# Per-tile completion semaphores for the scattered rows, and a bound on row transfers in flight on the GpSimd queue

A Trainium2 kernel in raw Bass, reviewed for correctness before it was run.

## The reference

~~~python
import numpy as np
import jax
import jax.numpy as jnp
def _softmax(x, axis=-1):
    return jax.nn.softmax(x, axis=axis)
def _gelu(x):
    return jax.nn.gelu(x, approximate=True)
def _silu(x):
    return jax.nn.silu(x)
def _sigmoid(x):
    return jax.nn.sigmoid(x)
def _layernorm(x, axis=-1, eps=1e-05):
    m = jnp.mean(x, axis=axis, keepdims=True)
    v = jnp.var(x, axis=axis, keepdims=True)
    return (x - m) / jnp.sqrt(v + eps)
def _scatter_add(tgt, idx, src, axis=0):
    return tgt.at[idx].add(src)
def _segment_sum(src, seg, n):
    return jax.ops.segment_sum(src, seg, n)
kernel_name = 'mk_metaformer_d1_conv_nchw256_r2_adef15'
def setup_inputs(seed: int=0):
    np.random.seed(seed)
    _w = jnp.asarray
    def _rec_inputs():
        import jax
        import jax.numpy as jnp
        _gk = jax.random.key(seed)
        x = -0.0003929 + 0.9999 * jax.random.normal(jax.random.fold_in(_gk, 1), (16, 128, 32, 32), jnp.float32)
        return x
    x = _rec_inputs()
    def _L0_conv_setup():
        import jax, jax.numpy as jnp
        import numpy as np
        HEADS = 4
        HEAD_DIM = 32
        DIM = 128
        HIDDEN = HEADS * HEAD_DIM
        SCALE = HEAD_DIM ** (-0.5)
        def rmsnorm(x, g):
            inv = jax.lax.rsqrt(jnp.sum(x * x, axis=1, keepdims=True) + 1e-12)
            return x * inv * (g * x.shape[1] ** 0.5)[None, :, None, None]
        key = jax.random.key(seed)
        k1, k2, k3 = jax.random.split(key, 3)
        b, H, W = (16, 32, 32)
        x = jax.random.normal(k1, (b, DIM, H, W), dtype=jnp.float32)
        W_qkv = jax.random.normal(k2, (3 * HIDDEN, DIM), dtype=jnp.float32) * DIM ** (-0.5)
        W_out = jax.random.normal(k3, (DIM, HIDDEN), dtype=jnp.float32) * HIDDEN ** (-0.5)
        b_out = jnp.zeros((DIM,), dtype=jnp.float32)
        g_norm = jnp.ones((DIM,), dtype=jnp.float32)
        g_out = jnp.ones((DIM,), dtype=jnp.float32)
        return {'x': x, 'W_qkv': W_qkv, 'W_out': W_out, 'b_out': b_out, 'g_norm': g_norm, 'g_out': g_out}
    _L0_conv_all = _L0_conv_setup()
    _L0_conv_in = {k: v for k, v in _L0_conv_all.items() if k in ('W_qkv', 'W_out', 'b_out', 'g_norm', 'g_out')}
    del _L0_conv_all
    def _L0_ffn_setup():
        import jax, jax.numpy as jnp
        import numpy as np
        B, T, D, H, E = (16, 2048, 128, 256, 8)
        key = jax.random.key(seed)
        ks = jax.random.split(key, 5)
        x = jax.random.normal(ks[0], (B, T, D), dtype=jnp.float32)
        gate_w = jax.random.normal(ks[1], (D, E), dtype=jnp.float32) * 0.02
        gate_b = jnp.zeros((E,), dtype=jnp.float32)
        W1 = jax.random.normal(ks[2], (E, D, H), dtype=jnp.float32) * 0.02
        b1 = jnp.zeros((E, H), dtype=jnp.float32)
        W2 = jax.random.normal(ks[3], (E, H, D), dtype=jnp.float32) * 0.02
        b2 = jnp.zeros((E, D), dtype=jnp.float32)
        return {'x': x, 'gate_w': gate_w, 'gate_b': gate_b, 'W1': W1, 'b1': b1, 'W2': W2, 'b2': b2}
    _L0_ffn_all = _L0_ffn_setup()
    _L0_ffn_in = {k: v for k, v in _L0_ffn_all.items() if k in ('gate_w', 'gate_b', 'W1', 'b1', 'W2', 'b2')}
    del _L0_ffn_all
    return {'x': x, 'L0_conv_W_qkv': _L0_conv_in['W_qkv'], 'L0_conv_W_out': _L0_conv_in['W_out'], 'L0_conv_b_out': _L0_conv_in['b_out'], 'L0_conv_g_norm': _L0_conv_in['g_norm'], 'L0_conv_g_out': _L0_conv_in['g_out'], 'L0_ffn_gate_w': _L0_ffn_in['gate_w'], 'L0_ffn_gate_b': _L0_ffn_in['gate_b'], 'L0_ffn_W1': _L0_ffn_in['W1'], 'L0_ffn_b1': _L0_ffn_in['b1'], 'L0_ffn_W2': _L0_ffn_in['W2'], 'L0_ffn_b2': _L0_ffn_in['b2']}
def reference(x, L0_conv_W_qkv, L0_conv_W_out, L0_conv_b_out, L0_conv_g_norm, L0_conv_g_out, L0_ffn_gate_w, L0_ffn_gate_b, L0_ffn_W1, L0_ffn_b1, L0_ffn_W2, L0_ffn_b2):
    import jax
    import jax.numpy as jnp
    def _L0_conv_ref(x, W_qkv, W_out, b_out, g_norm, g_out):
        import jax, jax.numpy as jnp
        import numpy as np
        HEADS = 4
        HEAD_DIM = 32
        DIM = 128
        HIDDEN = HEADS * HEAD_DIM
        SCALE = HEAD_DIM ** (-0.5)
        def rmsnorm(x, g):
            inv = jax.lax.rsqrt(jnp.sum(x * x, axis=1, keepdims=True) + 1e-12)
            return x * inv * (g * x.shape[1] ** 0.5)[None, :, None, None]
        b, c, H, W = x.shape
        n = H * W
        xn = rmsnorm(x, g_norm)
        qkv = jnp.einsum('bchw,oc->bohw', xn, W_qkv)
        qkv = qkv.reshape(b, 3, HEADS, HEAD_DIM, n)
        q, k, v = (qkv[:, 0], qkv[:, 1], qkv[:, 2])
        q = jax.nn.softmax(q, axis=-2)
        k = jax.nn.softmax(k, axis=-1)
        context = jnp.einsum('bhdn,bhen->bhde', k, v)
        out = jnp.einsum('bhde,bhdn->bhen', context, q) * SCALE
        out = out.reshape(b, HIDDEN, H, W)
        out = jnp.einsum('bchw,oc->bohw', out, W_out) + b_out[None, :, None, None]
        return rmsnorm(out, g_out)
    def _L0_ffn_ref(x, gate_w, gate_b, W1, b1, W2, b2):
        import jax, jax.numpy as jnp
        import numpy as np
        B, T, D, H, E = (16, 2048, 128, 256, 8)
        Bb, Tt, Dd = x.shape
        Ee = gate_w.shape[1]
        xf = x.reshape(-1, Dd)
        N = xf.shape[0]
        logits = xf @ gate_w + gate_b
        probs = jax.nn.softmax(logits, axis=-1)
        top2_vals, top2_idx = jax.lax.top_k(probs, 2)
        cw = jnp.zeros((N, Ee), dtype=xf.dtype).at[jnp.arange(N)[:, None], top2_idx].add(top2_vals)
        def step(acc, params):
            w1, bb1, w2, bb2, we = params
            h = jax.nn.gelu(xf @ w1 + bb1, approximate=False)
            y = h @ w2 + bb2
            return (acc + we[:, None] * y, None)
        out, _ = jax.lax.scan(step, jnp.zeros_like(xf), (W1, b1, W2, b2, cw.T))
        return out.reshape(Bb, Tt, Dd)
    def _gn(v, G=32, eps=1e-05):
        B_, C_, H_, W_ = v.shape
        g = v.reshape(B_, G, C_ // G, H_, W_)
        m = jnp.mean(g, axis=(2, 3, 4), keepdims=True)
        s = jnp.var(g, axis=(2, 3, 4), keepdims=True)
        return ((g - m) / jnp.sqrt(s + eps)).reshape(v.shape)
    def _ln_c(v, eps=1e-06):
        m = jnp.mean(v, axis=1, keepdims=True)
        s = jnp.var(v, axis=1, keepdims=True)
        return (v - m) / jnp.sqrt(s + eps)
    def _ln_t(v, eps=1e-05):
        m = jnp.mean(v, axis=-1, keepdims=True)
        s = jnp.var(v, axis=-1, keepdims=True)
        return (v - m) / jnp.sqrt(s + eps)
    def _to_tokens(v):
        B_, C_, H_, W_ = v.shape
        return v.reshape(B_, C_, H_ * W_).transpose(0, 2, 1)
    def _from_tokens(t, like):
        B_, C_, H_, W_ = like.shape
        return t.transpose(0, 2, 1).reshape(B_, C_, H_, W_)
    x = x + _L0_conv_ref(_ln_c(x), L0_conv_W_qkv, L0_conv_W_out, L0_conv_b_out, L0_conv_g_norm, L0_conv_g_out)
    t = _to_tokens(x)
    t = t + _L0_ffn_ref(_ln_t(t), L0_ffn_gate_w, L0_ffn_gate_b, L0_ffn_W1, L0_ffn_b1, L0_ffn_W2, L0_ffn_b2)
    x = _from_tokens(t, x)
    return x
_drawn_inputs = setup_inputs
def setup_inputs(seed=0):
    import zlib
    import numpy as np
    out = dict(_drawn_inputs(seed))
    spreads = {'L0_conv_b_out': (0.0, 0.1),
     'L0_conv_g_norm': (1.0, 0.6),
     'L0_conv_g_out': (1.0, 0.2),
     'L0_ffn_gate_b': (0.0, 0.616),
     'L0_ffn_b1': (0.0, 0.8),
     'L0_ffn_b2': (0.0, 0.515)}
    factors = {'L0_ffn_gate_w': 4.05, 'L0_ffn_W1': 8.0, 'L0_ffn_W2': 8.0}
    for name, (base, spread) in spreads.items():
        noise = np.random.default_rng([zlib.crc32(name.encode()), seed]).standard_normal(out[name].shape)
        drawn = base * np.exp(spread * noise) if base else spread * noise
        out[name] = jnp.asarray(drawn.astype(out[name].dtype))
    for name, factor in factors.items():
        out[name] = (out[name] * factor).astype(out[name].dtype)
    return out
~~~

## The kernel before

This version passed the check below.

Parts that the change does not touch are left out, as marked.

~~~python
from contextlib import ExitStack
import concourse.bass as bass
from concourse import mybir
ALU = mybir.AluOpType
ACT = mybir.ActivationFunctionType
X_AXIS = mybir.AxisListType.X
F32 = mybir.dt.float32
BF16 = mybir.dt.bfloat16
I32 = mybir.dt.int32
P = 128
BATCH, CH, TOK = 16, 128, 1024
TILES = TOK // P
HALF = TOK // 2
HT = HALF // P
HEADS, HEAD_DIM = 4, 32
EXPERTS, HIDDEN = 8, 256
KT = HIDDEN // P
LN_C_EPS, LN_T_EPS, RMS_EPS = 1e-6, 1e-5, 1e-12
GROUPS = (2,) * 8
MAX_GROUP = max(GROUPS)
FIRST = tuple(sum(GROUPS[:g]) for g in range(len(GROUPS)))
ROWS = 256
SUB = ROWS // P
BLOCKS = tuple(2 * TOK * size // ROWS + EXPERTS - 1 for size in GROUPS)
BLOCK0 = tuple(sum(BLOCKS[:g]) for g in range(len(GROUPS)))
MAX_BLOCKS, ALL_BLOCKS = max(BLOCKS), sum(BLOCKS)
MOST = MAX_GROUP * TOK // ROWS
CAP = MAX_GROUP * TOK + ROWS
REGION = EXPERTS * CAP + (EXPERTS - 1) * ROWS
WROW = 2 * HIDDEN + KT + CH + 2
B1_COL, B2_COL = 2 * HIDDEN, 2 * HIDDEN + KT
Q_COL, K_COL, V_COL = EXPERTS, EXPERTS + P, EXPERTS + 2 * P
QKV = V_COL + P
WIDE = P + EXPERTS
F_TILES = ((0, 1, 2), (3, 4, 5), (6, 7))
RING = 6
VALUES = 4
OUT_BUFS = 2
X1_RING, XF_RING, BACK_RING, YG_RING, OUT_RING = 8, 2, 3, 16, 4
PERIOD = 42
PACE = tuple((0.6, 0.6, 0.6, 0.8)[n] if n < 4 else 1.0 for n in range(BATCH))
START = tuple(int(4 * sum(PERIOD * PACE[m] for m in range(n))) / 4 for n in range(BATCH))
PE_SLOT = {"X0": 0.5, "X1": 2.25, "Q0": 15, "Q1": 16.25, "Q2": 17, "Q3": 19, "Q4": 20.25, "Q5": 21.5, "Q6": 22.25,
           "Q7": 23, "KT": 27, "KB": 30.75, "C": 37, "T0": 39, "CT": 40.75, "T1": 41.25, "M": 43.75, "F0": 46, "F1": 46.75,
           "F2": 48, "count": 86}
BANK_OF = {"X0": 2, "X1": 3, "Q0": 3, "Q1": 0, "Q2": 1, "Q3": 2, "Q4": 3, "Q5": 0, "Q6": 1, "Q7": 2, "KT": 0, "KB": 1,
           "C": 0, "T0": 1, "T1": 3, "CT": 0, "M": 0, "F0": 0, "F1": 1, "F2": 2, "count": 1, "Y0": 2, "Y1": 3}
ACT_SLOT = {"x_tok0": 1, "x_tok1": 3.75, "qkv": 15.75, "exp_q": 34, "exp_k": 34.25, "q_ch0": 40.75, "ctx_t": 41.75,
            "q_ch1": 42.25, "square0": 46.75, "square1": 48.5, "square2": 49, "exp": 76.5}
DVE_SLOT = {"bn1_0": 4.75, "bn1_1": 5.75, "stats1": 5.75, "inverse": 11.5, "gx": 24.25, "k_part": 24, "q_max": 26.75,
            "q_shift": 28, "k_max": 29, "k_shift": 31.5, "q_sum": 36, "q_norm": 36.75, "ctx": 39.75, "mix": 45.5,
            "norm0": 54, "norm1": 55, "norm2": 56, "x1": 58, "bn2_0": 59.5, "bn2_1": 60.75, "stats2": 62.25,
            "logits": 67, "scores": 72.25, "xf0": 77.75, "xf1": 79.25, "pick": 83, "place": 87.5, "table": 89}
POOL_SLOT = {"r1": 8.25, "rms": 51, "r2": 64.25, "send": 91}
SEND_STEP = FETCH_STEP = 1.25
LOAD_X = -12
UP, DOWN = 5.25, 10.5
XT, GELU, TAKE_Y = 1, 1.5, 1.5
BLOCK_AFTER, FETCH_AFTER, FETCH_PHASE = 3, 13, 28
SCALE, ADD, JOIN = 4, 6, 8.25
def at(n, slot):
    return START[n] + round(4 * PACE[n] * slot) / 4
def group_of(n):
    return max(g for g in range(len(GROUPS)) if FIRST[g] <= n)
def group_of_block(q):
    return max(g for g in range(len(GROUPS)) if BLOCK0[g] <= q)
def start_slot(g):
    last = FIRST[g] + GROUPS[g] - 1
    ready = at(last, POOL_SLOT["send"]) + 2 * TILES * SEND_STEP + BLOCK_AFTER
    return ready if g == 0 else max(ready, start_slot(g - 1) + PERIOD * GROUPS[g - 1])
def block_slot(q):
    g = group_of_block(q)
    return start_slot(g) + int(4 * PERIOD * GROUPS[g] * (q - BLOCK0[g]) / BLOCKS[g]) / 4
def fetch_slot(n):
    g = group_of(n)
    done = start_slot(g) + PERIOD * GROUPS[g] + FETCH_AFTER
    phase = START[BATCH - 1] + FETCH_PHASE
    turn = phase + PERIOD * -((phase - done) // PERIOD)
    if n > FIRST[g]:
        return fetch_slot(n - 1) + PERIOD
    return turn if g == 0 else max(turn, fetch_slot(n - 1) + PERIOD)
BLOCK_SLOT = [block_slot(q) for q in range(ALL_BLOCKS)]
FETCH_SLOT = [[fetch_slot(n) + FETCH_STEP * i for i in range(2 * TILES)] for n in range(BATCH)]
ADD_SLOT = [[FETCH_SLOT[n][2 * HT * (h + 1) - 1] + ADD for h in range(2)] for n in range(BATCH)]
JOIN_SLOT = [[FETCH_SLOT[n][2 * HT * (h + 1) - 1] + JOIN for h in range(2)] for n in range(BATCH)]
END = max(FETCH_SLOT[BATCH - 1]) + 40
def bank_order():
    names = list(PE_SLOT) + ["Y0", "Y1"]
    uses = [(at(n, PE_SLOT[name]), n, names.index(name), name) for n in range(BATCH) for name in PE_SLOT]
    uses += [(JOIN_SLOT[n][h], n, names.index(f"Y{h}"), f"Y{h}") for n in range(BATCH) for h in range(2)]
    return [(n, name) for _, n, _, name in sorted(uses)]
def wait(eng, sem, value):
    if value > 0:
        eng.wait_ge(sem, value)
def uses_before(q, r):
    return (q - r + RING - 1) // RING
def build(nc, x, w_qkv, w_out, b_out, g_norm, g_out, gate_w, gate_b, w1, b1, w2, b2, out):
    x_dram = x.rearrange("b c h w -> (b c) (h w)")
    out_dram = out.rearrange("b c h w -> (b c) (h w)")
    rows_in = [nc.dram_tensor(f"rows_in{i}", [REGION, CH], F32, kind="Internal").ap() for i in range(2)]
    rows_out = [nc.dram_tensor(f"rows_out{i}", [MAX_BLOCKS * ROWS, CH], F32, kind="Internal").ap() for i in range(OUT_BUFS)]
    experts = nc.dram_tensor("experts", [EXPERTS * P, WROW], F32, kind="Internal").ap()
    with ExitStack() as ctx:
        def sb(name, shape, dt=F32):
            return ctx.enter_context(nc.sbuf_tensor(name, shape, dt))
        def sem(name):
            return ctx.enter_context(nc.semaphore(name))
        ab = ctx.enter_context(nc.psum_tensor("ab", [P, 4, HALF], F32))
        h_ps = ctx.enter_context(nc.psum_tensor("h_ps", [P, 2, HALF], F32))
        t_ps = ctx.enter_context(nc.psum_tensor("t_ps", [P, HALF], F32))
        y_ps = ctx.enter_context(nc.psum_tensor("y_ps", [P, HALF], F32))
# ... lines 112 to 172 left out
        r2 = sb("r2", [P, TILES])
        xf_tok = sb("xf_tok", [P, XF_RING, TILES, CH])
        gate = sb("gate", [P, 6, TILES, EXPERTS])
        gate_stat = sb("gate_stat", [P, 6, TILES])
# ... lines 177 to 197 left out
        yb = sb("yb", [P, RING, SUB, CH])
        y_rows = sb("y_rows", [P, YG_RING, 2, CH])
        out_sb = sb("out_sb", [P, OUT_RING, HALF])
        s_load_qkv, s_load_small, s_experts = sem("load_qkv"), sem("load_small"), sem("experts_in_dram")
# ... lines 202 to 205 left out
        s_wqkv, s_wtr, s_wready = sem("wqkv_centered"), sem("weights_transposed"), sem("weights_ready")
        s_x_in = [sem("x_in0"), sem("x_in1")]
        s_x_tr, s_x_tok = sem("x_transposed"), sem("x_tok_done")
        s_st1, s_r1 = sem("stats1_step"), sem("r1_done")
        s_qkv_mm, s_qkv = sem("qkv_product"), sem("qkv_scaled")
        s_q_max, s_k_part = sem("q_max"), sem("k_part_max")
        s_inverse, s_gate_x, s_logits = sem("inverse_done"), sem("gate_x_done"), sem("logits_step")
        s_q_sub, s_k_sub = sem("q_shifted"), sem("k_shifted")
        s_kt_mm, s_k_max, s_kb_mm = sem("k_max_transposed"), sem("k_max_step"), sem("k_max_spread")
        s_exp_q, s_exp_k = sem("exp_q_done"), sem("exp_k_done")
        s_q_sum, s_q_norm = sem("q_sum_step"), sem("q_normalised")
        s_c_mm, s_ctx = sem("context"), sem("context_step")
        s_ct_mm, s_ctx_t = sem("context_transposed"), sem("context_t_done")
        s_m_mm, s_mix = sem("mix_product"), sem("mix_done")
        s_q_tr, s_q_ch = sem("q_transposed"), sem("q_ch_done")
        s_fin, s_ss = sem("attention_out"), sem("square_sum")
        s_rms, s_y, s_x1 = sem("rms_step"), sem("normed_out"), sem("x1_done")
        s_st2, s_r2, s_xf = sem("stats2_step"), sem("r2_done"), sem("xf_done")
        s_gate, s_gate_exp = sem("gate_step"), sem("gate_exp")
        s_count, s_place, s_plan = sem("rows_counted"), sem("place_step"), sem("plan_step")
        s_back = sem("row_back_done")
        s_sent = [sem(f"rows_sent{i}") for i in range(4)]
        s_zeroed = sem("tail_rows_zeroed")
        s_xb = [sem(f"block_in{r}") for r in range(RING)]
        s_wb = [sem(f"weights_in{r}") for r in range(RING)]
        s_bt, s_xt = sem("block_transposed"), sem("xt_done")
        s_up, s_gelu, s_down = sem("up_done"), sem("gelu_done"), sem("down_done")
        s_yb = sem("block_out_done")
        s_stored = [sem(f"block_stored{r}") for r in range(RING)]
        s_fetched = [sem(f"rows_fetched{r}") for r in range(YG_RING)]
        s_scaled, s_half, s_added = sem("rows_weighted"), sem("first_share_added"), sem("both_shares_added")
        s_join, s_out_sb = sem("out_transposed"), sem("out_half_done")
        s_out = [sem(f"out_stored{r}") for r in range(OUT_RING)]
        ST1, ST2, GATE, PLACE, PLAN = 5, 7, 15, 5, 17
        WREADY = 6
        POOL_CONSTS = 6 + EXPERTS
        READ_OUT = {"X0": (s_x_tok, 2, 1), "X1": (s_x_tok, 2, 2), "KT": (s_k_max, 2, 1), "KB": (s_k_sub, 1, 1),
                    "C": (s_ctx, 2, 2), "CT": (s_ctx_t, 1, 1), "M": (s_mix, 1, 1), "T0": (s_q_ch, 2, 1),
                    "T1": (s_q_ch, 2, 2), "F0": (s_y, 3, 1), "F1": (s_y, 3, 2), "F2": (s_y, 3, 3),
                    "count": (s_place, PLACE, 2), "Y0": (s_out_sb, 2, 1), "Y1": (s_out_sb, 2, 2)}
        READ_OUT.update({f"Q{t}": (s_qkv, TILES, t + 1) for t in range(TILES)})
        order = bank_order()
        last_read = {}
        for i, (n, name) in enumerate(order):
            last_read[n, name] = None, 0
            for m, other in reversed(order[:i]):
                if BANK_OF[other] == BANK_OF[name]:
# ... lines 253 to 264 left out
        def _(sp):
            def load_x(n):
                wait(sp, s_qkv_mm, (n - 1) * TILES)
                sp.dma_start(x_sb[:, n % 2, :], x_dram[n * P:(n + 1) * P, :]).then_inc(s_x_in[n % 2], 16)
            def values(at, count, top):
                _, got = nc.values_load_multi_w_load_instructions(
                    at, engines=[mybir.EngineType.SP], min_val=0, max_val=top,
                    skip_runtime_bounds_check_because="rows and experts are counted on the chip and clamped there")
                return got
            def zero_tails(p):
                sp.wait_ge(s_plan, PLAN * (p + 1))
                wait(sp, s_bt, BLOCK0[p - 1] if p > 0 else 0)
                first = 2 * MAX_BLOCKS
                for row in values(plan[0:1, p % 2, first:first + EXPERTS], EXPERTS, EXPERTS * CAP - ROWS):
                    sp.dma_start(rows_in[p % 2][bass.ds(row, ROWS), :].rearrange("(p s) c -> p (s c)", s=SUB),
                                 zeros[:, :]).then_inc(s_zeroed, 16)
            def load_block(q, rows):
                p = group_of_block(q)
                j, r = q - BLOCK0[p], q % RING
                if j == 0:
                    for n in range(FIRST[p], FIRST[p] + GROUPS[p]):
                        sp.wait_ge(s_sent[n % 4], 256 * (n // 4 + 1))
                    sp.wait_ge(s_zeroed, 16 * EXPERTS * (p + 1))
                if q == 0:
                    sp.wait_ge(s_experts, 16 * 5)
                    sp.wait_ge(s_spare, 16 * 2 * (EXPERTS - 1))
                if j % VALUES == 0:
                    some = min(VALUES, BLOCKS[p] - j)
                    rows[0] = values(plan[0:1, p % 2, j:j + some], some, REGION - ROWS)
                    rows[1] = values(plan[0:1, p % 2, MAX_BLOCKS + j:MAX_BLOCKS + j + some], some, (EXPERTS - 1) * P)
                wait(sp, s_bt, q - RING + 1)
                sp.dma_start(xb[:, r, :, :].rearrange("p s c -> p (s c)"),
                             rows_in[p % 2][bass.ds(rows[0][j % VALUES], ROWS), :].rearrange("(p s) c -> p (s c)", s=SUB)
                             ).then_inc(s_xb[r], 16)
                wait(sp, s_yb, q - RING + 1)
                sp.dma_start(wb[:, r, 0:B2_COL + CH],
                             experts[bass.ds(rows[1][j % VALUES], P), 0:B2_COL + CH]).then_inc(s_wb[r], 16)
            def store_block(q):
                p = group_of_block(q)
                j, r = q - BLOCK0[p], q % RING
                if j == 0 and p >= OUT_BUFS:
                    wait(sp, s_added, 2 * FIRST[p - OUT_BUFS + 1])
                sp.wait_ge(s_yb, q + 1)
                sp.dma_start(rows_out[p % OUT_BUFS][j * ROWS:(j + 1) * ROWS, :].rearrange("(p s) c -> p (s c)", s=SUB),
                             yb[:, r, :, :].rearrange("p s c -> p (s c)")).then_inc(s_stored[r], 16)
            def store_out(n, h):
                half = 2 * n + h
                sp.wait_ge(s_out_sb, half + 1)
                sp.dma_start(out_dram[n * P:(n + 1) * P, h * HALF:(h + 1) * HALF],
                             out_sb[:, half % OUT_RING, :]).then_inc(s_out[half % OUT_RING], 16)
            def load_experts():
                for k in range(KT):
                    sp.dma_start(wide[:, :, HIDDEN + k * CH:HIDDEN + (k + 1) * CH],
                                 w2[:, k * P:(k + 1) * P, :]).then_inc(s_experts, 16)
                sp.dma_start(wide[:, :, 0:HIDDEN], w1).then_inc(s_experts, 16)
                sp.dma_start(wide[:, :, B2_COL:B2_COL + CH],
                             b2.unsqueeze(1).broadcast_to((EXPERTS, P, CH))).then_inc(s_experts, 16)
                sp.wait_ge(s_wready, WREADY)
                sp.dma_start(wide[:, :, B1_COL:B2_COL].rearrange("e p k -> p e k"),
                             b1_t[:, :].rearrange("p (e k) -> p e k", k=KT)).then_inc(s_experts, 16)
                sp.wait_ge(s_const, POOL_CONSTS)
                for i in range(2):
                    for j in range(EXPERTS - 1):
                        spare = rows_in[i][EXPERTS * CAP + j * ROWS:EXPERTS * CAP + (j + 1) * ROWS, :]
                        sp.dma_start(spare.rearrange("(p s) c -> p (s c)", s=SUB), zeros[:, :]).then_inc(s_spare, 16)
            wide = experts.rearrange("(e p) w -> e p w", p=P)
            load_x(0)
            sp.dma_start(wqkv_raw[:, :, :], w_qkv.rearrange("(j o) c -> o j c", j=3)).then_inc(s_load_qkv, 16)
            sp.dma_start(g_norm_bc[:, :], g_norm.partition_broadcast(P)).then_inc(s_load_qkv, 16)
            load_x(1)
            load_experts()
            rows = {}
            for g in ticks():
                for n in range(2, BATCH):
                    if g == at(n, LOAD_X):
                        load_x(n)
# ... lines 341 to 343 left out
                for q in range(ALL_BLOCKS):
                    if g == BLOCK_SLOT[q] - 5:
                        load_block(q, rows)
                    if g == BLOCK_SLOT[q] + DOWN + 4:
                        store_block(q)
                for n in range(BATCH):
                    for h in range(2):
                        if g == JOIN_SLOT[n][h] + 3:
                            store_out(n, h)
            for r in range(OUT_RING):
                sp.wait_ge(s_out[r], 16 * (2 * BATCH // OUT_RING))
        @block.gpsimd
        def _(pool):
# ... lines 357 to 377 left out
            def power(n, g):
                if g == at(n, POOL_SLOT["r1"]):
                    wait(pool, s_qkv, n * TILES)
                    pool.wait_ge(s_st1, n * ST1 + ST1)
                    pool.tensor_tensor(r1[:, :], st1[:, 4, :], minus_half[:, :], ALU.pow).then_inc(s_r1, 1)
                if g == at(n, POOL_SLOT["rms"]):
                    wait(pool, s_y, n * 3)
                    pool.wait_ge(s_ss, (n + 1) * TILES)
                    pool.tensor_tensor(ss[:, 1, :], ss[:, 0, :], rms_eps[:, :], ALU.add).then_inc(s_rms, 1)
                    pool.wait_ge(s_rms, n * 2 + 1)
                    pool.tensor_tensor(r_rms[:, :], ss[:, 1, :], minus_half[:, :], ALU.pow).then_inc(s_rms, 1)
                if g == at(n, POOL_SLOT["r2"]):
                    wait(pool, s_xf, n * 2)
                    pool.wait_ge(s_st2, n * ST2 + ST2)
                    pool.tensor_tensor(r2[:, :], st2[:, 3, :], minus_half[:, :], ALU.pow).then_inc(s_r2, 1)
            def send(n, i):
                t, k = i // 2, i % 2
                if i == 0:
                    pool.wait_ge(s_xf, n * 2 + 2)
                    pool.wait_ge(s_place, PLACE * (n + 1))
                    g = group_of(n)
                    wait(pool, s_bt, BLOCK0[g - 1] if g > 0 else 0)
                pool.indirect_dma_start(
                    out=rows_in[group_of(n) % 2],
                    out_offset=bass.IndirectOffsetOnAxis(ap=row_of[:, n % X1_RING, k, t:t + 1], axis=0),
                    in_=xf_tok[:, n % XF_RING, t, :], in_offset=None).then_inc(s_sent[n % 4], 16)
            def fetch(n, i):
                t, k, p = i // 2, i % 2, group_of(n)
                r = (n * TILES + t) % YG_RING
                if i == 0:
                    pool.wait_ge(s_back, p + 1)
                    all_stored(pool, BLOCK0[p] + BLOCKS[p])
                if k == 0 and t % HT == 0:
                    wait(pool, s_added, n * 2 + t // HT + 1 - YG_RING // HT)
                pool.indirect_dma_start(
                    out=y_rows[:, r, k, :], out_offset=None, in_=rows_out[p % OUT_BUFS][0:BLOCKS[p] * ROWS, :],
                    in_offset=bass.IndirectOffsetOnAxis(
                        ap=row_back[:, p % BACK_RING, n - FIRST[p], k, t:t + 1], axis=0)
                ).then_inc(s_fetched[r], 16)
            pool.wait_ge(s_const, POOL_CONSTS)
            for g in ticks():
                for n in range(BATCH):
                    power(n, g)
                    for i in range(2 * TILES):
                        if g == at(n, POOL_SLOT["send"]) + SEND_STEP * i:
                            send(n, i)
                        if g == FETCH_SLOT[n][i]:
                            fetch(n, i)
        @block.scalar
        def _(act):
            act.dma_start(w_out_raw[:, :], w_out).then_inc(s_load_small, 16)
            act.dma_start(g_out_bc[:, :], g_out.partition_broadcast(P)).then_inc(s_load_small, 16)
            act.dma_start(b_out_bc[:, 0:P], b_out.partition_broadcast(P)).then_inc(s_load_small, 16)
            act.dma_start(gate_b_bc[:, :], gate_b.partition_broadcast(P)).then_inc(s_load_small, 16)
            act.dma_start(gate_w_sb[:, :], gate_w).then_inc(s_load_small, 16)
            act.dma_start(g_out_col[:, :], g_out.unsqueeze(1)).then_inc(s_load_small, 16)
            act.dma_start(b_out_col[:, :], b_out.unsqueeze(1)).then_inc(s_load_small, 16)
            act.dma_start(b1_raw[:, :], b1.rearrange("e (k p) -> (e k) p", p=P)).then_inc(s_load_small, 16)
            def attention(n, g):
                for h in [h for h in range(2) if g == at(n, ACT_SLOT[f"x_tok{h}"])]:
                    if h == 0:
                        wait(act, s_x1, n - 1)
                    act.wait_ge(s_x_tr, n * 2 + h + 1)
                    act.activation(x_tok[:, n % 2, h * HT:(h + 1) * HT, :].rearrange("p t c -> p (t c)"),
                                   ab[:, BANK_OF[f"X{h}"], :], ACT.Copy).then_inc(s_x_tok, 1)
                for t in [t for t in range(TILES) if g == at(n, ACT_SLOT["qkv"] + 1.1 * t)]:
                    if t == 0:
                        act.wait_ge(s_r1, n + 1)
                        act.wait_ge(s_const, POOL_CONSTS)
# ... lines 447 to 468 left out
                for h in [h for h in range(3) if g == at(n, ACT_SLOT[f"square{h}"])]:
                    if h == 0:
                        wait(act, s_rms, n * 2)
                    act.wait_ge(s_fin, n * 3 + h + 1)
                    for k, t in enumerate(F_TILES[h]):
                        act.activation(square[:, t, :], ab[:, BANK_OF[f"F{h}"], k * WIDE:k * WIDE + P], ACT.Square,
                                       accum_out=ss[:, 0, t:t + 1]).then_inc(s_ss, 1)
# ... lines 476 to 484 left out
            def weigh(n, t):
                k = n * TILES + t
                r = k % YG_RING
                act.wait_ge(s_fetched[r], 32 * (k // YG_RING + 1))
                for i in range(2):
                    act.activation(y_rows[:, r, i, :], y_rows[:, r, i, :], ACT.Copy,
# ... lines 491 to 507 left out
            for g in ticks():
                for n in range(BATCH):
                    attention(n, g)
                    for t in range(TILES):
                        if g == FETCH_SLOT[n][2 * t + 1] + SCALE:
                            weigh(n, t)
                for q in range(ALL_BLOCKS):
                    if g == BLOCK_SLOT[q] + XT:
                        take_xt(q)
                    for k in range(KT):
                        if g == BLOCK_SLOT[q] + UP + GELU + 0.5 * k:
                            gelu(q, k)
                for n in range(BATCH):
                    for h in range(2):
                        if g == JOIN_SLOT[n][h] + 1.25:
                            take_out(n, h)
        @block.vector
        def _(dve):
# ... lines 526 to 528 left out
            for i in range(HEADS):
                rows = slice(i * HEAD_DIM, (i + 1) * HEAD_DIM)
                for j in range(HEADS):
                    dve.memset(head_mask[rows, j * HEAD_DIM:(j + 1) * HEAD_DIM],
                               float(HEAD_DIM) ** -0.5 if i == j else 0.0).then_inc(s_index, 1)
            dve.memset(picked[:, TILES, :], 0.0).then_inc(s_index, 1)
            consts = 4 + HEADS * HEADS + 1
# ... lines 536 to 540 left out
            then(dve.tensor_reduce(w_mean[:, :], wqkv_c[:, :, :], X_AXIS, ALU.add), s_wqkv, 2)
            then(dve.tensor_scalar(w_mean[:, :], w_mean[:, :], 1.0 / CH, None, ALU.mult), s_wqkv, 3)
            for j in range(3):
                dve.tensor_scalar(wqkv_raw[:, j, :], wqkv_c[:, j, :], w_mean[:, j:j + 1], None,
                                  ALU.subtract).then_inc(s_wqkv, 1)
            dve.wait_ge(s_wtr, 1)
            dve.tensor_copy(wqkv_t[:, Q_COL:QKV], h_ps[:, 0, 0:3 * P]).then_inc(s_wqkv, 1)
            dve.wait_ge(s_load_small, 16 * 8)
            dve.tensor_scalar(g_out_bc[:, :], g_out_bc[:, :], float(CH) ** 0.5, None, ALU.mult).then_inc(s_wready, 1)
            dve.tensor_scalar(b_out_bc[:, 0:P], b_out_bc[:, 0:P], 1.0 / HEADS, None, ALU.mult).then_inc(s_wready, 1)
            dve.tensor_scalar(b_out_rows[:, :], ones[:, :], b_out_col[:, 0:1], None, ALU.mult).then_inc(s_fold, 1)
            dve.wait_ge(s_wtr, 2)
            dve.tensor_copy(w_out_t[:, 0:P], h_ps[:, 1, 0:P]).then_inc(s_wready, 1)
# ... lines 554 to 560 left out
            dve.tensor_copy(w_out_t[:, P:WIDE], h_ps[:, 1, 0:EXPERTS]).then_inc(s_wready, 1)
            dve.tensor_scalar(b_out_bc[:, P:WIDE], h_ps[:, 1, P:WIDE], 1.0 / HEADS, None, ALU.mult).then_inc(s_wready, 1)
            dve.wait_ge(s_index, consts)
            dve.tensor_copy(region[:, :], region_i[:, :]).then_inc(s_index, 1)
            dve.tensor_copy(full[:, :], full_i[:, :]).then_inc(s_index, 1)
            dve.tensor_scalar(upto[:, :, :], upto_i[:, :, :], 0.0, None, ALU.is_ge).then_inc(s_index, 1)
            dve.tensor_copy(block_no[:, :], block_i[:, :]).then_inc(s_index, 1)
            dve.tensor_scalar(block_row[:, :], block_i[:, :], float(ROWS), None, ALU.mult).then_inc(s_index, 1)
            dve.wait_ge(s_index, consts + 5)
            dve.wait_ge(s_wready, WREADY)
            def per_head(k):
                return q_stat[:, k, :].rearrange("p (t h) -> p t h", h=HEADS)
            def over_dims(k):
                return per_head(k).unsqueeze(3).broadcast_to((P, TILES, HEADS, HEAD_DIM))
            q_heads = qkv[:, :, Q_COL:K_COL].rearrange("p t (h d) -> p t h d", d=HEAD_DIM)
            def attention(n, g):
# ... lines 577 to 609 left out
                if g == at(n, DVE_SLOT["k_max"]):
                    dve.wait_ge(s_kt_mm, n + 1)
                    then(dve.tensor_reduce(k_max[:, :], ab[:, BANK_OF["KT"], 0:P], X_AXIS, ALU.max), s_k_max, n * 2 + 1)
                    wait(dve, s_kb_mm, n)
                    dve.tensor_scalar(k_diag[:, :], ident[:, :], k_max[:, 0:1], None, ALU.mult).then_inc(s_k_max, 1)
                if g == at(n, DVE_SLOT["k_shift"]):
                    dve.wait_ge(s_kb_mm, n + 1)
# ... lines 617 to 638 left out
                for h in [h for h in range(3) if g == at(n, DVE_SLOT[f"norm{h}"])]:
# ... lines 640 to 644 left out
                    bank = ab[:, BANK_OF[f"F{h}"], :]
                    for k, t in enumerate(tiles):
                        dve.scalar_tensor_tensor(
                            out=x1_tok[:, n % X1_RING, t, :], in0=bank[:, k * WIDE:k * WIDE + P],
# ... lines 649 to 664 left out
                    if h == 1:
                        last.then_inc(s_st2, 1)
                if g == at(n, DVE_SLOT["stats2"]):
                    dve.wait_ge(s_st2, n * ST2 + 1)
                    stats2(n * ST2)
                if g == at(n, DVE_SLOT["logits"]):
                    dve.wait_ge(s_y, n * 3 + 3)
                    then(dve.tensor_tensor(gate_f[:, :, :], gate_f[:, :, :], gate_x[:, n % 2, :, :], ALU.add),
                         s_logits, n * 3 + 1)
                    dve.wait_ge(s_r2, n + 1)
                    then(dve.tensor_tensor(gate_f[:, :, :], gate_f[:, :, :], over_experts(r2[:, :]), ALU.mult),
                         s_logits, n * 3 + 2)
                    wait(dve, s_gate, n * GATE)
                    dve.tensor_tensor(logits, gate_f[:, :, :], gate_b_bc[:, :].unsqueeze(1).broadcast_to(
                        (P, TILES, EXPERTS)), ALU.add).then_inc(s_logits, 1)
                if g == at(n, DVE_SLOT["scores"]):
                    scores(n)
                for h in [h for h in range(2) if g == at(n, DVE_SLOT[f"xf{h}"])]:
                    if h == 0:
                        dve.wait_ge(s_r2, n + 1)
                        if n >= XF_RING:
                            dve.wait_ge(s_sent[(n - XF_RING) % 4], 256 * ((n - XF_RING) // 4 + 1))
                    for t in range(h * HT, (h + 1) * HT):
                        last = dve.tensor_scalar(xf_tok[:, n % XF_RING, t, :], x1[:, t, :], st2[:, 5, t:t + 1],
                                                 r2[:, t:t + 1], ALU.subtract, ALU.mult)
                    last.then_inc(s_xf, 1)
                if g == at(n, DVE_SLOT["pick"]):
                    choose(n)
                if g == at(n, DVE_SLOT["place"]):
                    find_rows(n)
                if g == at(n, DVE_SLOT["table"]) and n + 1 in FIRST + (BATCH,):
                    make_plan(group_of(n))
            def stats1(base):
                mean_e, m2_e, mean_o, m2_o = (bn1[:, :, k] for k in (1, 2, 4, 5))
                dve.tensor_tensor(st1[:, 0, :], mean_e, mean_o, ALU.subtract)
                then(dve.tensor_tensor(st1[:, 1, :], m2_e, m2_o, ALU.add), s_st1, base + 2)
                dve.tensor_scalar(st1[:, 3, :], st1[:, 1, :], 1.0 / CH, RMS_EPS * LN_C_EPS / CH, ALU.mult, ALU.add)
                then(dve.scalar_tensor_tensor(out=st1[:, 2, :], in0=st1[:, 0, :], scalar=0.25, in1=st1[:, 0, :],
                                              op0=ALU.mult, op1=ALU.mult), s_st1, base + 3)
                then(dve.tensor_tensor(st1[:, 2, :], st1[:, 2, :], st1[:, 3, :], ALU.add), s_st1, base + 4)
                dve.tensor_scalar(st1[:, 4, :], st1[:, 2, :], 1.0 + RMS_EPS / CH, None, ALU.mult).then_inc(s_st1, 1)
            def stats2(base):
                mean_e, m2_e, mean_o, m2_o = (bn2[:, :, k] for k in (1, 2, 4, 5))
                then(dve.tensor_tensor(st2[:, 0, :], mean_e, mean_o, ALU.subtract), s_st2, base + 2)
                then(dve.tensor_tensor(st2[:, 4, :], mean_e, mean_o, ALU.add), s_st2, base + 3)
                then(dve.tensor_tensor(st2[:, 1, :], m2_e, m2_o, ALU.add), s_st2, base + 4)
                dve.tensor_scalar(st2[:, 5, :], st2[:, 4, :], 0.5, None, ALU.mult)
                dve.tensor_scalar(st2[:, 1, :], st2[:, 1, :], 1.0 / CH, LN_T_EPS, ALU.mult, ALU.add).then_inc(s_st2, 1)
                then(dve.scalar_tensor_tensor(out=st2[:, 2, :], in0=st2[:, 0, :], scalar=0.25, in1=st2[:, 0, :],
# ... lines 714 to 718 left out
            def over_experts(stat):
                return stat.unsqueeze(2).broadcast_to((P, TILES, EXPERTS))
            def scores(n):
                dve.wait_ge(s_logits, n * 3 + 3)
# ... lines 723 to 747 left out
            def find_rows(n):
                base, i = n * PLACE, n - FIRST[group_of(n)]
                counts = ab[:, BANK_OF["count"], 0:(TILES + 1) * EXPERTS].rearrange("p (t e) -> p t e", e=EXPERTS)
                start = region[:, :] if i == 0 else start_row[:, (n - 1) % 2, :]
                dve.wait_ge(s_count, n + 1)
                dve.tensor_tensor(start_row[:, n % 2, :], counts[:, TILES, :], start, ALU.add).then_inc(s_place, 1)
# ... lines 754 to 761 left out
            def make_plan(p):
# ... lines 763 to 801 left out
                dve.wait_ge(s_plan, base + PLAN)
                wait(dve, s_added, FIRST[p - BACK_RING + 1] * 2 if p >= BACK_RING else 0)
                dve.tensor_tensor(row_back[:, p % BACK_RING, 0:size, :, :].rearrange("p i k t -> p (i k t)"),
                                  moved_by[:, 0:size, :, :].rearrange("p i k t -> p (i k t)"),
# ... lines 806 to 830 left out
        def _(pe):
            def claim(n, name):
# ... lines 833 to 835 left out
                return ab[:, BANK_OF[name], :]
            def turn(n, name, src, done):
                bank = claim(n, name)
                for k in range(HT):
                    last = pe.transpose(bank[:, k * P:(k + 1) * P], src(k), ident[:, :])
                last.then_inc(done, 1)
            def attention(n, g):
# ... lines 843 to 848 left out
                for t in [t for t in range(TILES) if g == at(n, PE_SLOT[f"Q{t}"])]:
                    if t == 0:
                        pe.wait_ge(s_wqkv, 8)
                    pe.matmul(claim(n, f"Q{t}")[:, 0:QKV], x_sb[:, n % 2, t * P:(t + 1) * P], wqkv_t[:, :], start=True,
                              stop=True).then_inc(s_qkv_mm, 1)
                if g == at(n, PE_SLOT["KT"]):
                    pe.wait_ge(s_k_part, n * 3 + 3)
                    pe.transpose(claim(n, "KT")[:, 0:P], k_part[:, :], ident[:, :]).then_inc(s_kt_mm, 1)
                if g == at(n, PE_SLOT["KB"]):
                    pe.wait_ge(s_k_max, n * 2 + 2)
                    pe.matmul(claim(n, "KB")[:, 0:P], ones[:, :], k_diag[:, :], start=True, stop=True).then_inc(s_kb_mm, 1)
                if g == at(n, PE_SLOT["C"]):
                    pe.wait_ge(s_exp_k, n + 1)
# ... lines 862 to 874 left out
                if g == at(n, PE_SLOT["M"]):
                    pe.wait_ge(s_ctx_t, n + 1)
                    pe.wait_ge(s_wready, WREADY)
                    pe.matmul(claim(n, "M")[:, 0:WIDE], ctx_t[:, :], w_out_t[:, :], start=True,
                              stop=True).then_inc(s_m_mm, 1)
                for h in [h for h in range(3) if g == at(n, PE_SLOT[f"F{h}"])]:
                    if h == 0:
# ... lines 882 to 931 left out
            def prepare_weights():
# ... lines 933 to 941 left out
                pe.transpose(h_ps[:, 1, P:P + n_b1], b1_raw[:, :], ident[0:n_b1, 0:n_b1])
                pe.matmul(h_ps[:, 1, 2 * P:P + WIDE], ones[:, :], gate_w_sb[:, :], start=True, stop=True).then_inc(s_wtr, 1)
                pe.wait_ge(s_fold, 3)
                pe.wait_ge(s_wready, 4)
                pe.matmul(h_ps[:, 1, 0:EXPERTS], w_out_raw[:, :], gate_g[:, :], start=True, stop=True)
                pe.matmul(h_ps[:, 1, P:WIDE], b_out_rows[:, :], gate_g[:, :], start=True, stop=True).then_inc(s_wtr, 1)
            for g in ticks():
                if g == at(0, PE_SLOT["Q0"] - 1):
# ... lines 950 to 962 left out
_INS = ['x', 'L0_conv_W_qkv', 'L0_conv_W_out', 'L0_conv_b_out', 'L0_conv_g_norm', 'L0_conv_g_out',
        'L0_ffn_gate_w', 'L0_ffn_gate_b', 'L0_ffn_W1', 'L0_ffn_b1', 'L0_ffn_W2', 'L0_ffn_b2']
_OUTS = [((16, 128, 32, 32), 'float32')]
def kernel(**inputs):
# ... lines 967 to 972 left out
    for name in _INS:
        a = _np.ascontiguousarray(inputs[name])
        arrays[f"in_{name}_dram"] = a
        args.append(nc.dram_tensor(f"in_{name}_dram", a.shape, _mybir.dt.from_np(a.dtype), kind="ExternalInput").ap())
    for i, (shape, dtype) in enumerate(_OUTS):
        dt = _mybir.dt.from_np(_np.dtype(dtype))
        args.append(nc.dram_tensor(f"out_{i}_dram", shape, dt, kind="ExternalOutput").ap())
# ... lines 980 to 984 left out
~~~

## The change

The kernel scatters token rows to expert regions and later gathers them back with indirect DMAs issued from GpSimd. This version limits how many of these moves are outstanding: before starting a pair of transfers, GpSimd waits for the pair issued `MOVING` turns earlier, counting sends and fetches in one common order. To make each send pair waitable by itself, the four per-image send semaphores become sixteen, one per tile and image parity. The load and normalisation waits are restated in the new counts.

~~~diff
--- before.py
+++ after.py
@@ -35,8 +35,9 @@
 F_TILES = ((0, 1, 2), (3, 4, 5), (6, 7))
 RING = 6
 VALUES = 4
 OUT_BUFS = 2
+MOVING = 2
 X1_RING, XF_RING, BACK_RING, YG_RING, OUT_RING = 8, 2, 3, 16, 4
 PERIOD = 42
 PACE = tuple((0.6, 0.6, 0.6, 0.8)[n] if n < 4 else 1.0 for n in range(BATCH))
 START = tuple(int(4 * sum(PERIOD * PACE[m] for m in range(n))) / 4 for n in range(BATCH))
@@ -223,9 +224,9 @@
         s_st2, s_r2, s_xf = sem("stats2_step"), sem("r2_done"), sem("xf_done")
         s_gate, s_gate_exp = sem("gate_step"), sem("gate_exp")
         s_count, s_place, s_plan = sem("rows_counted"), sem("place_step"), sem("plan_step")
         s_back = sem("row_back_done")
-        s_sent = [sem(f"rows_sent{i}") for i in range(4)]
+        s_sent = [sem(f"rows_sent{i}") for i in range(2 * TILES)]
         s_zeroed = sem("tail_rows_zeroed")
         s_xb = [sem(f"block_in{r}") for r in range(RING)]
         s_wb = [sem(f"weights_in{r}") for r in range(RING)]
         s_bt, s_xt = sem("block_transposed"), sem("xt_done")
@@ -282,9 +283,10 @@
                 p = group_of_block(q)
                 j, r = q - BLOCK0[p], q % RING
                 if j == 0:
                     for n in range(FIRST[p], FIRST[p] + GROUPS[p]):
-                        sp.wait_ge(s_sent[n % 4], 256 * (n // 4 + 1))
+                        for t in range(TILES):
+                            sp.wait_ge(s_sent[n % 2 * TILES + t], 32 * (n // 2 + 1))
                     sp.wait_ge(s_zeroed, 16 * EXPERTS * (p + 1))
                 if q == 0:
                     sp.wait_ge(s_experts, 16 * 5)
                     sp.wait_ge(s_spare, 16 * 2 * (EXPERTS - 1))
@@ -399,9 +401,9 @@
                     wait(pool, s_bt, BLOCK0[g - 1] if g > 0 else 0)
                 pool.indirect_dma_start(
                     out=rows_in[group_of(n) % 2],
                     out_offset=bass.IndirectOffsetOnAxis(ap=row_of[:, n % X1_RING, k, t:t + 1], axis=0),
-                    in_=xf_tok[:, n % XF_RING, t, :], in_offset=None).then_inc(s_sent[n % 4], 16)
+                    in_=xf_tok[:, n % XF_RING, t, :], in_offset=None).then_inc(s_sent[n % 2 * TILES + t], 16)
             def fetch(n, i):
                 t, k, p = i // 2, i % 2, group_of(n)
                 r = (n * TILES + t) % YG_RING
                 if i == 0:
@@ -413,16 +415,33 @@
                     out=y_rows[:, r, k, :], out_offset=None, in_=rows_out[p % OUT_BUFS][0:BLOCKS[p] * ROWS, :],
                     in_offset=bass.IndirectOffsetOnAxis(
                         ap=row_back[:, p % BACK_RING, n - FIRST[p], k, t:t + 1], axis=0)
                 ).then_inc(s_fetched[r], 16)
+            def room(turn):
+                if turn < MOVING:
+                    return
+                _, n, t, back = moves[turn - MOVING]
+                if back:
+                    k = n * TILES + t
+                    pool.wait_ge(s_fetched[k % YG_RING], 32 * (k // YG_RING + 1))
+                else:
+                    pool.wait_ge(s_sent[n % 2 * TILES + t], 32 * (n // 2 + 1))
+            moves = sorted([(at(n, POOL_SLOT["send"]) + SEND_STEP * (2 * t + 1), n, t, False)
+                            for n in range(BATCH) for t in range(TILES)] +
+                           [(FETCH_SLOT[n][2 * t + 1], n, t, True) for n in range(BATCH) for t in range(TILES)])
+            turn_of = {(n, t, back): k for k, (_, n, t, back) in enumerate(moves)}
             pool.wait_ge(s_const, POOL_CONSTS)
             for g in ticks():
                 for n in range(BATCH):
                     power(n, g)
                     for i in range(2 * TILES):
                         if g == at(n, POOL_SLOT["send"]) + SEND_STEP * i:
+                            if i % 2 == 0:
+                                room(turn_of[n, i // 2, False])
                             send(n, i)
                         if g == FETCH_SLOT[n][i]:
+                            if i % 2 == 0:
+                                room(turn_of[n, i // 2, True])
                             fetch(n, i)
         @block.scalar
         def _(act):
             act.dma_start(w_out_raw[:, :], w_out).then_inc(s_load_small, 16)
@@ -682,9 +701,10 @@
                 for h in [h for h in range(2) if g == at(n, DVE_SLOT[f"xf{h}"])]:
                     if h == 0:
                         dve.wait_ge(s_r2, n + 1)
                         if n >= XF_RING:
-                            dve.wait_ge(s_sent[(n - XF_RING) % 4], 256 * ((n - XF_RING) // 4 + 1))
+                            for t in range(TILES):
+                                dve.wait_ge(s_sent[(n - XF_RING) % 2 * TILES + t], 32 * ((n - XF_RING) // 2 + 1))
                     for t in range(h * HT, (h + 1) * HT):
                         last = dve.tensor_scalar(xf_tok[:, n % XF_RING, t, :], x1[:, t, :], st2[:, 5, t:t + 1],
                                                  r2[:, t:t + 1], ALU.subtract, ALU.mult)
                     last.then_inc(s_xf, 1)
~~~

## The check

The check is the build for the chip, then a run in the instruction-level simulator with its race detector on. The run must end, and the outputs must be finite and agree with the reference within bounds. The ways it can end:

A. it passes
B. a data race: two accesses to the same memory (SBUF, PSUM or DRAM) that nothing orders, a PSUM bank conflict among them
C. a semaphore race: a wait that different increments can meet, or an increment or clear that is not ordered with a wait and can change what the wait sees
D. deadlock or hang: instructions wait on each other for ever, whether the build finds the cycle, the simulator stops, or the run times out
E. NaN or inf turns up in an output or on the way
F. wrong values: finite, but they differ from the reference by more than the check allows
G. a read of memory that was never written or still holds another tile's data, or an access out of bounds
H. the build refuses the kernel: no space, an operand or instruction that the hardware rules do not allow, or a check of the builder such as low-precision accumulation
I. the chip stops the program with an error

## The review, before the run

**Send counts.** `send(n, i)` now increments `s_sent[n % 2 * TILES + t]`, which parses as `(n % 2) * 8 + t` and spans 0..15. The list has `2 * TILES` = 16 entries. Tile `t` of image `n` adds 16 for `k = 0` and 16 for `k = 1`. After image `n`, `n // 2 + 1` images of that parity have been sent, so the total is `32 * (n // 2 + 1)`. SP, DVE and `room` all wait for that value. DVE uses `n - XF_RING` in both index and count; at n = 2 it waits for 32, at n = 15 (image 13) for 224. The largest value reached is 256.

**Coverage of the old wait.** The old 256 covered 16 DMAs of one image. SP and DVE now loop over all eight `t`, so the same 16 DMAs are covered. The read of `rows_in`, the rewrite of `xf_tok` and the later rewrite of `row_of` keep their order.

**Sharing one semaphore between n and n+2.** This deserves the least trust. Image n+2 belongs to the next group, and its send waits only for `s_bt` at `BLOCK0[g - 1]`, where `g` is that next group. It may therefore increment before SP reaches its wait for image n. With four semaphores the next user was n+4, and its `s_bt` wait did follow SP's wait.

The new sharing is harmless if the increments themselves are ordered. `room` waits for pair (n, t) two turns after it, and at least the eight turns of image n+1 lie before (n+2, t). So 32 can only come from image n, and later increments only raise a monotone count. `s_stored[r]` appears to have the same shape: GpSimd's `all_stored` call is not ordered against the next group's stores. That version passed, though the helper's body is not shown.

**Two increments inside a pair.** Both transfers of a pair may be in flight on one semaphore. No wait stops at the intermediate 16, and every wait is for the full 32. The Trainium skill's DMA page ("DMA: Bandwidth & Descriptors") warns about counts filled by a later transfer; that does not arise here. `s_fetched` already works this way.

**Can `room` wait for something not yet issued?** The two transfers of a pair are 1.25 slots apart and successive pairs of one stream 2.5 apart, for sends and fetches alike. Sorting by the second transfer is thus the same as sorting by the first. Ties fall to `n`, as in the loop `for n in range(BATCH)`.

One image's sends take 16 × 1.25 = 20 slots. Images start sending at least 25 slots apart, and fetches 42 apart, so at most two streams interleave.
- Order A, B, A: turn k-2 issued its second transfer 1.25 slots before turn k.
- Order B, A, A: turn k-2 started no later than k-1, which is 2.5 before k, so it is also finished issuing.
- Order B, B, A: k-2 finished issuing before k-1 began.

The target is always already issued. Its completion depends on no later GpSimd instruction, so no cycle arises.

**Fetch side.** `room` uses `s_fetched[k % YG_RING]` and `32 * (k // YG_RING + 1)`, the same formula as `weigh`. The `s_added` wait that frees `y_rows` is unchanged.

**Python scope.** `moves` and `turn_of` are built before the first call of `room`. Keys are `(n, t, back)` and match the lookups. All slots are quarters, so comparisons are exact.

**Resources.** The visible semaphores come to a little over a hundred, and twelve more stay under the 256 on the core, of which some are reserved. No SBUF or PSUM is added.

**Numerics, indices and fresh reads.** No operand, offset or buffer shape changes, and PSUM is untouched.

**Remaining doubt.** An unshown line still using `s_sent` with the old count of 256 would stall. The visible users were all converted, and unshown parts are stated to be untouched.

Chances: A 90%, B 2%, C 4%, D 2%, E 0.3%, F 0.5%, G 0.3%, H 0.6%, I 0.3%.

Forecast: A.

## The result

The version passed the check. It also gave the right result on a Trainium2 chip.

## An earlier try

An earlier version of this change failed with a semaphore race:

~~~text
SemaphoreRace: Pool (I-4132) waits for semaphore $156 rows_sent0 >= 16, which can be met by Pool (I-4115) (incremented it to 16) and also by Pool (I-4129) (incremented it to 48): on hardware the wait may pass after either.
~~~

From that version to this one:

~~~diff
--- before.py
+++ after.py
@@ -30,19 +30,19 @@
 WROW = 2 * HIDDEN + KT + CH + 2
 B1_COL, B2_COL = 2 * HIDDEN, 2 * HIDDEN + KT
 Q_COL, K_COL, V_COL = EXPERTS, EXPERTS + P, EXPERTS + 2 * P
 QKV = V_COL + P
 WIDE = P + EXPERTS
 F_TILES = ((0, 1, 2), (3, 4, 5), (6, 7))
 RING = 6
 VALUES = 4
 OUT_BUFS = 2
-MOVING = 3
+MOVING = 2
 X1_RING, XF_RING, BACK_RING, YG_RING, OUT_RING = 8, 2, 3, 16, 4
 PERIOD = 42
 PACE = tuple((0.6, 0.6, 0.6, 0.8)[n] if n < 4 else 1.0 for n in range(BATCH))
 START = tuple(int(4 * sum(PERIOD * PACE[m] for m in range(n))) / 4 for n in range(BATCH))
 PE_SLOT = {"X0": 0.5, "X1": 2.25, "Q0": 15, "Q1": 16.25, "Q2": 17, "Q3": 19, "Q4": 20.25, "Q5": 21.5, "Q6": 22.25,
            "Q7": 23, "KT": 27, "KB": 30.75, "C": 37, "T0": 39, "CT": 40.75, "T1": 41.25, "M": 43.75, "F0": 46, "F1": 46.75,
            "F2": 48, "count": 86}
 BANK_OF = {"X0": 2, "X1": 3, "Q0": 3, "Q1": 0, "Q2": 1, "Q3": 2, "Q4": 3, "Q5": 0, "Q6": 1, "Q7": 2, "KT": 0, "KB": 1,
            "C": 0, "T0": 1, "T1": 3, "CT": 0, "M": 0, "F0": 0, "F1": 1, "F2": 2, "count": 1, "Y0": 2, "Y1": 3}
@@ -219,19 +219,19 @@
         s_ct_mm, s_ctx_t = sem("context_transposed"), sem("context_t_done")
         s_m_mm, s_mix = sem("mix_product"), sem("mix_done")
         s_q_tr, s_q_ch = sem("q_transposed"), sem("q_ch_done")
         s_fin, s_ss = sem("attention_out"), sem("square_sum")
         s_rms, s_y, s_x1 = sem("rms_step"), sem("normed_out"), sem("x1_done")
         s_st2, s_r2, s_xf = sem("stats2_step"), sem("r2_done"), sem("xf_done")
         s_gate, s_gate_exp = sem("gate_step"), sem("gate_exp")
         s_count, s_place, s_plan = sem("rows_counted"), sem("place_step"), sem("plan_step")
         s_back = sem("row_back_done")
-        s_sent = [sem(f"rows_sent{i}") for i in range(4)]
+        s_sent = [sem(f"rows_sent{i}") for i in range(2 * TILES)]
         s_zeroed = sem("tail_rows_zeroed")
         s_xb = [sem(f"block_in{r}") for r in range(RING)]
         s_wb = [sem(f"weights_in{r}") for r in range(RING)]
         s_bt, s_xt = sem("block_transposed"), sem("xt_done")
         s_up, s_gelu, s_down = sem("up_done"), sem("gelu_done"), sem("down_done")
         s_yb = sem("block_out_done")
         s_stored = [sem(f"block_stored{r}") for r in range(RING)]
         s_fetched = [sem(f"rows_fetched{r}") for r in range(YG_RING)]
         s_scaled, s_half, s_added = sem("rows_weighted"), sem("first_share_added"), sem("both_shares_added")
@@ -278,19 +278,20 @@
                 first = 2 * MAX_BLOCKS
                 for row in values(plan[0:1, p % 2, first:first + EXPERTS], EXPERTS, EXPERTS * CAP - ROWS):
                     sp.dma_start(rows_in[p % 2][bass.ds(row, ROWS), :].rearrange("(p s) c -> p (s c)", s=SUB),
                                  zeros[:, :]).then_inc(s_zeroed, 16)
             def load_block(q, rows):
                 p = group_of_block(q)
                 j, r = q - BLOCK0[p], q % RING
                 if j == 0:
                     for n in range(FIRST[p], FIRST[p] + GROUPS[p]):
-                        sp.wait_ge(s_sent[n % 4], 256 * (n // 4 + 1))
+                        for t in range(TILES):
+                            sp.wait_ge(s_sent[n % 2 * TILES + t], 32 * (n // 2 + 1))
                     sp.wait_ge(s_zeroed, 16 * EXPERTS * (p + 1))
                 if q == 0:
                     sp.wait_ge(s_experts, 16 * 5)
                     sp.wait_ge(s_spare, 16 * 2 * (EXPERTS - 1))
                 if j % VALUES == 0:
                     some = min(VALUES, BLOCKS[p] - j)
                     rows[0] = values(plan[0:1, p % 2, j:j + some], some, REGION - ROWS)
                     rows[1] = values(plan[0:1, p % 2, MAX_BLOCKS + j:MAX_BLOCKS + j + some], some, (EXPERTS - 1) * P)
                 wait(sp, s_bt, q - RING + 1)
@@ -395,57 +396,57 @@
                 t, k = i // 2, i % 2
                 if i == 0:
                     pool.wait_ge(s_xf, n * 2 + 2)
                     pool.wait_ge(s_place, PLACE * (n + 1))
                     g = group_of(n)
                     wait(pool, s_bt, BLOCK0[g - 1] if g > 0 else 0)
                 pool.indirect_dma_start(
                     out=rows_in[group_of(n) % 2],
                     out_offset=bass.IndirectOffsetOnAxis(ap=row_of[:, n % X1_RING, k, t:t + 1], axis=0),
-                    in_=xf_tok[:, n % XF_RING, t, :], in_offset=None).then_inc(s_sent[n % 4], 16)
-            def landed(n, i, back):
-                if back:
-                    r = (n * TILES + i // 2) % YG_RING
-                    pool.wait_ge(s_fetched[r], 16 * ((n * TILES + i // 2) // YG_RING * 2 + i % 2 + 1))
-                else:
-                    pool.wait_ge(s_sent[n % 4], 16 * (n // 4 * 2 * TILES + i + 1))
+                    in_=xf_tok[:, n % XF_RING, t, :], in_offset=None).then_inc(s_sent[n % 2 * TILES + t], 16)
             def fetch(n, i):
                 t, k, p = i // 2, i % 2, group_of(n)
                 r = (n * TILES + t) % YG_RING
                 if i == 0:
                     pool.wait_ge(s_back, p + 1)
                     all_stored(pool, BLOCK0[p] + BLOCKS[p])
                 if k == 0 and t % HT == 0:
                     wait(pool, s_added, n * 2 + t // HT + 1 - YG_RING // HT)
                 pool.indirect_dma_start(
                     out=y_rows[:, r, k, :], out_offset=None, in_=rows_out[p % OUT_BUFS][0:BLOCKS[p] * ROWS, :],
                     in_offset=bass.IndirectOffsetOnAxis(
                         ap=row_back[:, p % BACK_RING, n - FIRST[p], k, t:t + 1], axis=0)
                 ).then_inc(s_fetched[r], 16)
+            def room(turn):
+                if turn < MOVING:
+                    return
+                _, n, t, back = moves[turn - MOVING]
+                if back:
+                    k = n * TILES + t
+                    pool.wait_ge(s_fetched[k % YG_RING], 32 * (k // YG_RING + 1))
+                else:
+                    pool.wait_ge(s_sent[n % 2 * TILES + t], 32 * (n // 2 + 1))
+            moves = sorted([(at(n, POOL_SLOT["send"]) + SEND_STEP * (2 * t + 1), n, t, False)
+                            for n in range(BATCH) for t in range(TILES)] +
+                           [(FETCH_SLOT[n][2 * t + 1], n, t, True) for n in range(BATCH) for t in range(TILES)])
+            turn_of = {(n, t, back): k for k, (_, n, t, back) in enumerate(moves)}
             pool.wait_ge(s_const, POOL_CONSTS)
-            moves = sorted([(at(n, POOL_SLOT["send"]) + SEND_STEP * i, n, i, False) for n in range(BATCH)
-                            for i in range(2 * TILES)] +
-                           [(FETCH_SLOT[n][i], n, i, True) for n in range(BATCH) for i in range(2 * TILES)],
-                           key=lambda m: m[:3])
-            turn = {(n, i, back): k for k, (_, n, i, back) in enumerate(moves)}
-            def room(n, i, back):
-                k = turn[n, i, back] - MOVING
-                if k >= 0:
-                    landed(*moves[k][1:])
             for g in ticks():
                 for n in range(BATCH):
                     power(n, g)
                     for i in range(2 * TILES):
                         if g == at(n, POOL_SLOT["send"]) + SEND_STEP * i:
-                            room(n, i, False)
+                            if i % 2 == 0:
+                                room(turn_of[n, i // 2, False])
                             send(n, i)
                         if g == FETCH_SLOT[n][i]:
-                            room(n, i, True)
+                            if i % 2 == 0:
+                                room(turn_of[n, i // 2, True])
                             fetch(n, i)
         @block.scalar
         def _(act):
             act.dma_start(w_out_raw[:, :], w_out).then_inc(s_load_small, 16)
             act.dma_start(g_out_bc[:, :], g_out.partition_broadcast(P)).then_inc(s_load_small, 16)
             act.dma_start(b_out_bc[:, 0:P], b_out.partition_broadcast(P)).then_inc(s_load_small, 16)
             act.dma_start(gate_b_bc[:, :], gate_b.partition_broadcast(P)).then_inc(s_load_small, 16)
             act.dma_start(gate_w_sb[:, :], gate_w).then_inc(s_load_small, 16)
             act.dma_start(g_out_col[:, :], g_out.unsqueeze(1)).then_inc(s_load_small, 16)
@@ -695,19 +696,20 @@
                     wait(dve, s_gate, n * GATE)
                     dve.tensor_tensor(logits, gate_f[:, :, :], gate_b_bc[:, :].unsqueeze(1).broadcast_to(
                         (P, TILES, EXPERTS)), ALU.add).then_inc(s_logits, 1)
                 if g == at(n, DVE_SLOT["scores"]):
                     scores(n)
                 for h in [h for h in range(2) if g == at(n, DVE_SLOT[f"xf{h}"])]:
                     if h == 0:
                         dve.wait_ge(s_r2, n + 1)
                         if n >= XF_RING:
-                            dve.wait_ge(s_sent[(n - XF_RING) % 4], 256 * ((n - XF_RING) // 4 + 1))
+                            for t in range(TILES):
+                                dve.wait_ge(s_sent[(n - XF_RING) % 2 * TILES + t], 32 * ((n - XF_RING) // 2 + 1))
                     for t in range(h * HT, (h + 1) * HT):
                         last = dve.tensor_scalar(xf_tok[:, n % XF_RING, t, :], x1[:, t, :], st2[:, 5, t:t + 1],
                                                  r2[:, t:t + 1], ALU.subtract, ALU.mult)
                     last.then_inc(s_xf, 1)
                 if g == at(n, DVE_SLOT["pick"]):
                     choose(n)
                 if g == at(n, DVE_SLOT["place"]):
                     find_rows(n)
                 if g == at(n, DVE_SLOT["table"]) and n + 1 in FIRST + (BATCH,):
~~~

## Which parts matter

Each of these was run through the same check:

- the change without its part at lines 227 to 227 (from `s_sent = [sem(f"rows_sent{i}") for i in range(4)]`) of the kernel before: was refused by the build ("IndexError: list index out of range /   line 1000, in kernel: build(nc, *args) /   line 265, in build: @block.sync")
- the change without its part at lines 286 to 286 (from `sp.wait_ge(s_sent[n % 4], 256 * (n // 4 + 1))`) of the kernel before: deadlocked ("DeadlockException: Deadlock detected! / simulate(): machine quiescent with 14 timeline(s) still parked — deadlock: /   core 0 I-12842: parked on DeviceAcquire { device: Engine { engine: PE, component: WAIT_STAGE }, role: OTHER, parts: DeviceParts { mask: 65535, mode: 0 } }")
- the change without its part at lines 403 to 403 (from `in_=xf_tok[:, n % XF_RING, t, :], in_offset=None).then_inc(s_sent[n % `) of the kernel before: failed with a semaphore race ("SemaphoreRace: Pool (I-4247) waits for semaphore $156 rows_sent0 >= 32, which can be met by Pool (I-4227) (incremented it to 16), Pool (I-4238) (incremented it to 32) and also by Pool (I-4241) (incremented it to 48), Pool (I-4244) (incremented it to 64): on hardware the wait may pass after either.")

## Why

**A wait that only one pair can meet.** This is what the change turns on, and two failing runs decide it. The earlier try kept four send semaphores, gave all 16 sends of an image to one, and let the fourth move wait for the first: `rows_sent0 >= 16`. Three sends could be in flight, and the tool named I-4115 (16) and I-4129 (48) as able to meet the wait.

The passing version with its `then_inc(s_sent[n % 4], 16)` restored failed in the same way. `room` waits from turn 2, so four sends of image 0 precede its first wait for 32. The tool lists increments to 16, 32, 48 and 64. Any two landed sends would satisfy that wait, while it is meant for tile 0. The Trainium skill's page "DMA: Bandwidth & Descriptors" supports this: completions need not follow issue order, and an intermediate count does not say which data landed.

With `s_sent[n % 2 * TILES + t]`, image n puts just two DMAs on a semaphore, and `32 * (n // 2 + 1)` is that semaphore's full count once both have landed. The two may land in either order, because no wait stops between them. A wait for the first 16 of a pair while both its transfers may be in flight would bring back the earlier try's fault (not run).

**Sharing between images n and n+2.** The second image's increments must follow the first's full count. Two paths ensure it:
- DVE waits `s_sent[(n - XF_RING) % 2 * TILES + t]` for all eight tiles before it rewrites `xf_tok`. Then `send` waits `pool.wait_ge(s_xf, n * 2 + 2)`. Parity 2 matches `XF_RING` = 2.
- `room` waits for each send pair two turns later, and the same tile of image n+2 is at least 16 turns later.

So a wait for `32 * (n // 2 + 1)` is met only when image n's pair has landed, even if SP arrives late.

**Restated totals.** With SP's old wait kept, the program deadlocked. SP's first `load_block` falls at slot 97.5 (`BLOCK_SLOT[0]` = 102.5) and would need `s_sent[0]` at 256. That semaphore now counts tile 0 of the even images, 32 each, so 256 needs all eight. Image 6 is loaded by SP's own `load_x(6)` at slot 181, later in SP's code. SP is the waiter, and what it waits for depends on instructions behind it. The tool text names only a parked PE instruction; this chain is read from the code. By the same reading DVE's old wait at n = 2 would also stall; that part was not run alone.

**List size.** With four semaphores kept, the build stopped on an `IndexError`, since indices run to 15.

**`room` never waits for an unissued pair.** For n from 4, sends start at 200 + 42k and end 18.75 later. Fetches start at 221 + 42k and last as long. The bursts do not overlap, and the sends of images 0 to 3 start at slots 54.5 to 148.25, so they end before any fetch. The pair two turns back is therefore fully issued. Its completion needs nothing later on GpSimd.

**`s_fetched`.** Pairs k and k + 16 share a semaphore. The later one waits on `s_added`, by schedule index the halves of the earlier image, and `weigh` uses the same full count of 32 per pair.

**Not settled.** No run removes `room` or varies `MOVING` in this version. The kernel before passed without a bound, so nothing here shows that two turns is the right number, or what it costs in time.

## On a chip

The version gave the right result on a Trainium2 chip, so the simulator's pass was borne out there. A simulator pass alone may leave open how many indirect DMAs the GpSimd queue can hold: the Trainium skill's page "Debugging Trainium Hangs" names too many descriptors for the SBUF carveout on that queue as a cause of hangs. Nothing shown says whether the simulator models this limit, or whether the kernel before came near it.

## The review in hindsight

The forecast was right. The deciding step was "No wait stops at the intermediate 16, and every wait is for the full 32", together with the check that the full count of image n precedes image n+2's increments. The earlier try and the run with the old send increment each failed at a wait for a partial count, 16 in the one and 32 in the other, which is the kind of fault that the first of these points rules out.

There is one real flaw. The review says of image n+2 that "its send waits only for `s_bt` at `BLOCK0[g - 1]`". `send` also contains `pool.wait_ge(s_xf, n * 2 + 2)`, and DVE raises that count for image n+2 only after waiting for all eight send counts of image n. This orders the shared semaphores without `room`. The review rested the whole case on `room`, which is sufficient, but it made the sharing look more fragile than it is.

The interleaving cases A, B, A and the rest were sound but not needed: with the given slots, send and fetch bursts never overlap. The closing remark that a leftover wait for 256 would stall matches the run in which SP's old wait was kept and the kernel deadlocked.

## What to carry to other kernels

When a wait must mean that one particular DMA landed, a sure way is to give each unit that is waited for its own semaphore, and to wait for the full total of everything that may be in flight on it, apart from later increments that are ordered after that total; a partial count of transfers in flight together can be met by a different transfer. When a semaphore is split or its index changes, restate the array size, the increments and every wait together: here a kept array size failed the build, a kept increment raced, and a kept wait deadlocked. For a semaphore that comes round again, find the wait that puts the next user's increments after the previous user's full count.
